# A change to a kernel

A Trainium2 kernel in Tile for eight cores. Each change is traced through the code before it is run; then its result is given, and at the end why.

## The inputs

From the reference program:

~~~python
kernel_name = 'mk_seq_preln_d1_jaxref_r8_a2981b'
_drawn_inputs = setup_float32
def setup_float32(seed: int=0):
    np.random.seed(seed)
    _w = jnp.asarray
    def _L0_attn_setup():
        import jax, jax.numpy as jnp
        import numpy as np
        D_K, D_MODEL, NUM_HEADS = (64, 128, 16)
        def _xavier(key, shape):
            fan_in, fan_out = (shape[-2], shape[-1])
            limit = float(np.sqrt(6.0 / (fan_in + fan_out)))
            return jax.random.uniform(key, shape, jnp.float32, -limit, limit)
        key = jax.random.key(0)
        kx, kq, kk, kv, ko = jax.random.split(key, 5)
        x = jax.random.normal(kx, (2, 256, D_MODEL), dtype=jnp.float32)
        w_q = _xavier(kq, (NUM_HEADS, D_MODEL, D_K))
        w_k = _xavier(kk, (NUM_HEADS, D_MODEL, D_K))
        w_v = _xavier(kv, (NUM_HEADS, D_MODEL, D_K))
        w_o = _xavier(ko, (NUM_HEADS * D_K, D_MODEL))
        return {'x': x, 'w_q': w_q, 'w_k': w_k, 'w_v': w_v, 'w_o': w_o}
    _L0_attn_in = _L0_attn_setup()
    def _L0_ffn_setup():
        import math
        import jax, jax.numpy as jnp
        import numpy as np
        B, S, D, F, E = (8, 256, 128, 512, 8)
        CAPACITY_FACTOR = 1.0
        key = jax.random.key(0)
        k1, k2, k3, k4 = jax.random.split(key, 4)
        x = jax.random.normal(k1, (B, S, D), dtype=jnp.float32)
        Wr = jax.random.normal(k2, (D, E), dtype=jnp.float32) * (1.0 / math.sqrt(D))
        W1 = jax.random.normal(k3, (E, D, F), dtype=jnp.float32) * (1.0 / math.sqrt(D))
        W2 = jax.random.normal(k4, (E, F, D), dtype=jnp.float32) * (1.0 / math.sqrt(F))
        return {'x': x, 'Wr': Wr, 'W1': W1, 'W2': W2}
    _L0_ffn_in = _L0_ffn_setup()
    _d = {'L0_attn_x': _L0_attn_in['x'], 'L0_attn_w_q': _L0_attn_in['w_q'], 'L0_attn_w_k': _L0_attn_in['w_k'], 'L0_attn_w_v': _L0_attn_in['w_v'], 'L0_attn_w_o': _L0_attn_in['w_o'], 'L0_ffn_Wr': _L0_ffn_in['Wr'], 'L0_ffn_W1': _L0_ffn_in['W1'], 'L0_ffn_W2': _L0_ffn_in['W2']}
    _x0 = _d['L0_attn_x']
    _d['L0_attn_x'] = jax.random.normal(jax.random.fold_in(jax.random.key(0), 1), (4, 1024, 128), dtype=_x0.dtype)
    del _x0
    return _d
def setup_float32(seed=0):
    import zlib
    import numpy as np
    out = dict(_drawn_inputs(seed))
    spreads = {}
    factors = {}
    for name, (base, spread) in spreads.items():
        noise = np.random.default_rng([zlib.crc32(name.encode()), seed]).standard_normal(out[name].shape)
        drawn = base * np.exp(spread * noise) if base else spread * noise
        out[name] = jnp.asarray(drawn.astype(out[name].dtype))
    for name, factor in factors.items():
        out[name] = (out[name] * factor).astype(out[name].dtype)
    return out
def setup_inputs():
    return {k: jnp.asarray(v).astype(jnp.bfloat16) for k, v in setup_float32(0).items()}
~~~

## The kernel

This version passes the check below. Parts that the changes do not touch are left out, as marked.

~~~python
import contextlib
import ml_dtypes
import numpy as np
import concourse.bass as bass
import concourse.tile as tile
from concourse import mybir
from concourse.libnrt import (
    PhysicalAddress,
    get_dma_mask_from_physical,
    logical_to_physical_core_id,
)
F32 = mybir.dt.float32
BF16 = mybir.dt.bfloat16
U32 = mybir.dt.uint32
ACTF = mybir.ActivationFunctionType
ALU = mybir.AluOpType
AX = mybir.AxisListType
POOL = mybir.EngineType.Pool
CHIP = [list(range(8))]
E_N = 8
S_BUFS, M_BUFS = 5, 3
CAP = 512.0
EPS = 1e-5
SHIFT, BIG, GATE = 20.0, 1e25, 12000.0
def input_shard_spec():
    return {"L0_attn_x": (("core_a", "core_b"), None, None)}
def route(arm, target_rank):
    rank = arm.logical % 8
    lg = arm.logical - rank + target_rank
    pd = logical_to_physical_core_id(lg, arm.node_id_4, trn_type="TRN2")
    pa = PhysicalAddress.from_phys(pd)
    mask = get_dma_mask_from_physical(arm.pa.phys, pd)
    return pa, mask
class Clocks:
    def __init__(self, m, s):
        self.pe = self.dve = self.act = 0
        self.m, self.s = [0] * m, [0] * s
        self.mi = self.si = self.none = 0
        self.exps_left = 64
        self.use_s = False
    def slot_free(self, kind):
        m = self.m[self.mi % len(self.m)]
        if kind == "any" and self.exps_left == 0:
            return min(m, self.s[self.si % len(self.s)])
        return m
    def do_task(self, start, cost, kind):
        self.pe = start + cost
        self.use_s = (
            kind == "any" and self.exps_left == 0
            and self.s[self.si % len(self.s)] < self.m[self.mi % len(self.m)]
        )
    def pick(self):
        if self.exps_left == 0 and self.act + 480 < self.dve + 598:
            return "act"
        return "dve"
    def hold(self):
        if self.use_s:
            ref = (self.s, self.si % len(self.s))
            self.si += 1
        else:
            ref = (self.m, self.mi % len(self.m))
            self.mi += 1
        ref[0][ref[1]] = 1e9
        return ref
    def release(self, ref, eng, cost):
        t = max(getattr(self, eng), self.pe + 200) + cost
        setattr(self, eng, t)
        ref[0][ref[1]] = t + 150
        return t + 150
    def evac(self, eng, cost):
        if eng == "none":
            t = self.pe + 200 + cost
            ref = self.hold()
            ref[0][ref[1]] = t
            return t
        return self.release(self.hold(), eng, cost)
    def qk_start(self, ready):
        n = len(self.s)
        f = [self.s[(self.si + i) % n] for i in range(4)]
        return max(self.pe, ready, f[0], f[1], max(f[2], f[3]) - 380)
    def do_qk(self, start, units=2):
        n = len(self.s)
        t = start + 110
        ends = []
        for _ in range(units):
            f = [(self.si + i) % n for i in range(2)]
            t = max(t, self.s[f[0]], self.s[f[1]]) + 264
            for k in f:
                self.act = max(self.act, t + 200) + 478
                self.s[k] = self.act + 150
            self.si += 2
            ends.append(self.act + 150)
            self.exps_left -= 1
        self.pe = t + 110
        return ends
def popcount(x):
    return bin(x).count("1")
def kernel(tc, ins, outs):
# ... lines 99 to 110 left out
    ):
        xt = cp.tile([128, 8, 128], BF16, name="xt")
# ... lines 113 to 120 left out
        wk = cp.tile([128, 8, 64], BF16, name="wk")
        wq = cp.tile([128, 8, 64], BF16, name="wq")
        wv = cp.tile([128, 8, 64], BF16, name="wv")
        for t, src in ((wk, wk_in), (wq, wq_in), (wv, wv_in)):
            nc.sync.dma_start(out=t[:], in_=src[bass.ds(spar * 8, 8), :, :].rearrange("h d k -> d h k"))
        wo = cp.tile([128, 4, 128], BF16, name="wo")
# ... lines 127 to 131 left out
        prevb = cp.tile([40, 129], BF16, name="prevb")
        nc.sync.dma_start(out=prevb[:], in_=tri[bass.ds(spid, 1), :, :].rearrange("o r m -> (o r) m"))
        wr = cp.tile([128, 8], BF16, name="wr")
        nc.sync.dma_start(out=wr[:], in_=wr_in[:, :])
        w1 = cp.tile([128, E_N, 512], BF16, name="w1")
        w2 = cp.tile([128, E_N, 4, 128], BF16, name="w2")
# ... lines 138 to 142 left out
        wka = cp.tile([128, 16, 64], BF16, name="wka")
        wqa = cp.tile([128, 16, 64], BF16, name="wqa")
        wva = cp.tile([128, 16, 64], BF16, name="wva")
        for t, src in ((wka, wk_in), (wqa, wq_in), (wva, wv_in)):
            nc.sync.dma_start(out=t[:], in_=src[:, :, :].rearrange("h d k -> d h k"))
        woa = cp.tile([128, 8, 128], BF16, name="woa")
        nc.sync.dma_start(out=woa[:], in_=wo_in[:, :].rearrange("(g p) d -> p g d", p=128))
        ppar = nc.gpsimd.partition_id() % 2
        ident = cp.tile([128, 128], BF16, name="ident")
# ... lines 152 to 156 left out
        vaug = [cp.tile([128, 8, 2, 65], BF16, name=f"vaug{i}") for i in range(4)]
        for v in vaug:
            nc.gpsimd.memset(v[:, :, :, 64:65], 1.0)
        lst = cp.tile([128, 128], BF16, name="lst")
# ... lines 161 to 165 left out
        iota8 = cp.tile([128, 8], U32, name="iota8")
        nc.gpsimd.iota(iota8[:], pattern=[[1, 8]], base=0, channel_multiplier=0, allow_small_or_imprecise_dtypes=True)
        epst = cp.tile([128, 1], F32, name="epst")
        nc.vector.memset(epst[:], EPS)
        sel = cp.tile([128, 5, 128], BF16, name="sel")
# ... lines 171 to 174 left out
        def after(inst, name):
            tc.add_manual_dep(
                inst.ins, name,
                mybir.DependencyInfo(mybir.DependencyClass.NoSync, mybir.DependencyReason.SCHED_ONLY),
            )
        gate = cp.tile([128, 1], F32, name="gate")
        sq = cp.tile([128, 2], F32, name="sq")
        ones = cp.tile([128, 128], F32, name="ones")
        nc.gpsimd.memset(ones[:], 1.0)
        def weight_norm(i, w):
            junk = wp.tile([128, 8, 16], BF16, name="junk")
            i = nc.scalar.activation(junk[:], w[:, :, 0:64:4], ACTF.Square, accum_out=sq[:, i:i + 1])
            after(i, last["xn3"])
        def set_gate():
            n = mslot([128, 1], F32, "norm")
            for i in range(2):
                nc.tensor.matmul(n, lhsT=ones[:], rhs=sq[:, i:i + 1], start=(i == 0), stop=(i == 1))
            nc.vector.tensor_scalar(gate[:], n, 0.25 * GATE, None, op0=ALU.is_lt)
        sim = Clocks(M_BUFS, S_BUFS)
        psend = cp.tile([128, 4, 128], BF16, name="psend")
        precv = cp.tile([128, 4, 128], BF16, name="precv")
        cnt_send = cp.tile([5, 8], BF16, name="cnt_send")
        cnt_recv = cp.tile([40, 8], BF16, name="cnt_recv")
        osend = cp.tile([128, 4, 128], BF16, name="osend")
        orecvA = cp.tile([128, 8, 2, 128], BF16, name="orecvA")
        orecvB = cp.tile([128, 8, 2, 128], BF16, name="orecvB")
        cnt_send2 = cp.tile([5, 8], BF16, name="cnt_send2")
        cnt_recv2 = cp.tile([40, 8], BF16, name="cnt_recv2")
        osend2 = cp.tile([128, 4, 128], BF16, name="osend2")
        orecv2 = cp.tile([128, 8, 4, 128], BF16, name="orecv2")
        okn = cp.tile([1, 1], F32, name="okn")
        flag = cp.tile([1, 1], mybir.dt.int32, name="flag")
        nc.gpsimd.memset(orecvA[:], 0.0)
        nc.gpsimd.memset(orecvB[:], 0.0)
        def mslot(shape, dt, name):
            if sim.use_s:
                t = psS.tile([128, 4, 128], F32, name="S", tag="S")
                return t[:] if len(shape) == 3 and shape[1] == 4 else t[:, :shape[1], :]
            return psM.tile(shape, dt, name=name, tag="M")[:]
        xn = cp.tile([128, 8, 128], BF16, name="xn")
        xnTt = cp.tile([128, 2, 512], BF16, name="xnT")
        xnT = [xnTt[:, i, :] for i in range(2)]
        xnTo = cp.tile([128, 512], BF16, name="xnTo")
        bown = cp.tile([128, 4, 128], F32, name="bown")
        base = [cp.tile([128, 2, 128], F32, name=f"base{j}") for j in range(4)]
        lnt = []
        for hf in range(2):
            lnt.append([
                cp.tile(shp, F32, name=f"ln{hf}{i}") for i, shp in enumerate(([128, 4, 6], [128, 4, 2], [128, 4], [128, 4], [128, 4]))
            ])
        def ln1_stats(hf, js):
            st = lnt[hf][0]
            for j in js:
                nc.vector.bn_stats(st[:, j, :], xt[:, 4 * hf + j, :])
        def ln1_rstd(hf):
            st, mv, lnv, rstd, nb = lnt[hf]
            for j in range(4):
                nc.vector.bn_aggr(mv[:, j, :], st[:, j, :])
            nc.scalar.activation(lnv[:], mv[:, :, 1], ACTF.Ln, bias=epst[:])
            nc.scalar.activation(rstd[:], lnv[:], ACTF.Exp, scale=-0.5)
# ... lines 235 to 247 left out
        def ln1_tp(hf):
            tp = mslot([128, 4, 128], BF16, "tp")
            for j in range(4):
                nc.tensor.transpose(tp[:, j, :], xn[:, 4 * hf + j, :], ident[:])
            nc.vector.tensor_copy(xnT[hf].rearrange("d (j p) -> d j p", j=4), tp)
        def ln1_base():
          for j in range(4):
            for hf in range(2):
                nc.gpsimd.tensor_tensor(base[j][:, hf], xt[:, 4 * hf + j], xn[:, 4 * hf + j], op=ALU.add)
        woc = cp.tile([128, 4, 128], BF16, name="woc")
        wom = cp.tile([128, 4], F32, name="wom")
        def centre_wo():
            i = nc.vector.tensor_reduce(wom[:], wo[:], axis=AX.X, op=ALU.add)
            after(i, last["part0"])
            nc.vector.tensor_scalar(wom[:], wom[:], 1.0 / 128, None, op0=ALU.mult)
            for g in range(4):
                i = nc.gpsimd.tensor_scalar(woc[:, g, :], wo[:, g, :], wom[:, g:g + 1], None, op0=ALU.subtract)
                after(i, last["pair0"])
        warm = cp.tile([128, 256], BF16, name="warm")
        nc.vector.memset(warm[:], 0.0)
        KT = [[cp.tile([128, 512], BF16, name=f"KT{i}_{c}") for c in range(2)] for i in range(4)]
        QT = [cp.tile([128, 2, 512], BF16, name=f"QT{i}") for i in range(4)]
        QL = [cp.tile([128, 2, 128], BF16, name=f"QL{i}") for i in range(4)]
        def hpw(w, hp):
            return w[:, 2 * hp:2 * hp + 2, :].rearrange("d h k -> d (h k)")
        def evac(eng, dst, src):
            if eng == "act":
                nc.scalar.copy(dst, src)
            else:
                nc.vector.tensor_copy(dst, src)
        def proj_kq(w, hp, dst, hf, eng="dve"):
            ps = mslot([128, 512], F32, "pj")
            nc.tensor.matmul(ps, lhsT=hpw(w, hp), rhs=xnT[hf], start=True, stop=True)
            if w is wk:
                nc.vector.tensor_scalar(dst, ps, gate[:], None, op0=ALU.mult)
            else:
                evac(eng, dst, ps)
        def proj_v(hp, hf, eng="dve"):
            ps = mslot([128, 4, 128], F32, "pv")
            for j in range(4):
                nc.tensor.matmul(
                    ps[:, j, :], lhsT=xnT[hf][:, 128 * j:128 * j + 128], rhs=hpw(wv, hp), start=True, stop=True
                )
            evac(eng, vaug[hp][:, 4 * hf:4 * hf + 4, :, 0:64], ps.rearrange("p j (h k) -> p j h k", h=2))
        def last_q(hp):
            nc.gpsimd.tensor_copy(QL[hp][:, 0, :], QT[hp][:, bass.ds(ppar, 1), 384:512].rearrange("p o c -> p (o c)"))
            nc.gpsimd.tensor_copy(QL[hp][:, 1, :], QT[hp][:, bass.ds(1 - ppar, 1), 384:512].rearrange("p o c -> p (o c)"))
        rdy = {}
        def proj_task(hp, parts):
            for kind, hf in parts:
                yield 0, 264
                if kind == "k":
                    proj_kq(wk, hp, KT[hp][hf][:], hf)
                elif kind == "q":
                    proj_kq(wq, hp, QT[hp][:, hf, :], hf)
                else:
                    proj_v(hp, hf)
                rdy[kind, hp, hf] = sim.evac("dve", 598)
                if kind == "q" and ("q", hp, 1 - hf) in rdy:
                    last_q(hp)
        zb = [cp.tile([128, 512], BF16, name=f"zb{i}") for i in range(8)]
        rcs = cp.tile([128, 8, 8], F32, name="rcs")
        def qcols(hp, qb):
            if qb % 4 == 3:
                return QL[hp][:, qb // 4, :]
            return QT[hp][:, qb // 4, 128 * (qb % 4):128 * (qb % 4) + 128]
        def qk(hp, qb, kh):
            q = qcols(hp, qb)
            p = wp.tile([128, 2, 4, 128], BF16, name="P", tag="P", bufs=16)
            s = [psS.tile([128, 4, 128], F32, name="S", tag="S") for _ in range(2)]
# ... lines 318 to 327 left out
        def pv_mms(o, hp, kh, p):
            for i in range(2):
                for k in range(4):
                    nc.tensor.matmul(
                        o[:, i, :], lhsT=p[:, i, k, :], rhs=vaug[hp][:, 4 * kh + k, i, :],
                        start=(kh == 0 and i == 0 and k == 0), stop=(kh == 1 and k == 3), skip_group_check=True,
                    )
        def pv_norm(o, hp, qb):
            rc = rcs[:, qb, 2 * hp:2 * hp + 2]
            nc.vector.reciprocal(rc, o[:, :, 64])
            i = nc.vector.tensor_tensor(
                zb[qb][:, 128 * hp:128 * hp + 128].rearrange("p (i k) -> p i k", i=2),
                o[:, :, 0:64], rc[:, :, None].to_broadcast([128, 2, 64]), op=ALU.mult,
            )
            last["pvn"] = i.ins.name
        oks = cp.tile([128, 8], F32, name="oks")
        okb = cp.tile([128, 8], BF16, name="okb")
        def in_range(dst, qb, also):
            sums = rcs[:, qb, :]
            t = wp.tile([128, 8], F32, name="rng")
            u = wp.tile([128, 8], F32, name="rng2")
            nc.gpsimd.tensor_scalar(t[:], sums, BIG, None, op0=ALU.is_le)
            nc.gpsimd.tensor_scalar(u[:], sums, 1.0 / BIG, None, op0=ALU.is_ge)
            nc.gpsimd.tensor_tensor(t[:], t[:], also, op=ALU.mult)
            nc.gpsimd.tensor_tensor(dst, t[:], u[:], op=ALU.mult)
        part = [cp.tile([128, 2, 128], F32, name=f"part{j}") for j in range(3)]
        OH = cp.tile([128, 4, 8], BF16, name="OH")
        hres = cp.tile([128, 4, 128], F32, name="hres")
        hpre = cp.tile([128, 4, 128], F32, name="hpre")
        ysb = [cp.tile([128, 128], F32, name=f"ysb{j}") for j in range(4)]
        zrdy = {}
        zT3 = cp.tile([128, 4, 128], BF16, name="zT3")
        hT3 = cp.tile([128, 128], BF16, name="hT3")
        hc = cp.tile([128, 2, 128], BF16, name="hc")
        def pre_last():
            st = wp.tile([128, 6], F32, name="st2")
            mv = wp.tile([128, 2], F32, name="mv2")
            hcf = cp.tile([128, 128], F32, name="hcf")
            nc.vector.bn_stats(st[:], hpre[:, 3, :])
            nc.vector.bn_aggr(mv[:], st[:])
            nc.gpsimd.tensor_tensor(hcf[:], hpre[:, 3, :], mv[:, 0:1].to_broadcast([128, 128]), op=ALU.subtract)
            nc.gpsimd.tensor_copy(hc[:, 0, :], hcf[:])
            nc.gpsimd.tensor_tensor(hc[:, 1, :], hcf[:], hc[:, 0, :], op=ALU.subtract)
        def z_attn(qb, then=None):
            yield max(zrdy[qb]), 264
            tp = mslot([128, 4, 128], BF16, "ztp")
            for g in range(4):
                nc.tensor.transpose(tp[:, g, :], zb[qb][:, 128 * g:128 * g + 128], ident[:])
            zT = wp.tile([128, 4, 128], BF16, name="zT")
            nc.vector.tensor_copy(zT[:], tp)
            r = sim.evac("dve", 331)
            yield r, 264
            a = mslot([128, 128], F32, "attn")
            for g in range(4):
                nc.tensor.matmul(a, lhsT=zT[:, g, :], rhs=wo[:, g, :], start=(g == 0), stop=(g == 3))
            j, hf = qb % 4, qb // 4
            if j < 3:
                i = nc.vector.tensor_copy(part[j][:, hf, :], a)
                last.setdefault("part0", i.ins.name)
            else:
                nc.vector.tensor_copy(psend[:, 3, :], a)
            r = sim.evac("dve", 200)
            if then is not None:
                then(r)
        def exact():
            pa = psM.tile([128, 4, 128], F32, name="fa", tag="M")[:]
            pb = psM.tile([128, 4, 128], F32, name="fb", tag="M")[:]
# ... lines 395 to 397 left out
            h2 = fp.tile([128, 128], BF16, name="fh2")
            ysbx = fp.tile([128, 4, 128], F32, name="fy")
            qT = fp.tile([64, 4, 128], BF16, name="fqT")
            kT = fp.tile([64, 2, 512], BF16, name="fkT")
            vt = fp.tile([128, 8, 64], BF16, name="fv")
            pr = fp.tile([128, 2, 512], BF16, name="fpr")
            pT = fp.tile([128, 8, 128], BF16, name="fpT")
            zt = fp.tile([128, 64, 64], BF16, name="fz")
            m2 = fp.tile([128, 2], F32, name="fm2")
            nm = fp.tile([128, 1], F32, name="fnm")
            s2 = fp.tile([128, 2], F32, name="fs2")
            rs = fp.tile([128, 1], F32, name="frs")
            at = lambda t, i: t[:, bass.ds(i, 1), :].rearrange("p o d -> p (o d)")
            def transposes(src):
                for k in range(8):
                    nc.tensor.matmul(ps[k // 4][:, k % 4, :], lhsT=src(k), rhs=ident[:], start=True, stop=True)
                for hf in range(2):
                    nc.vector.tensor_copy(pT[:, 4 * hf:4 * hf + 4, :], ps[hf])
            with tc.For_i(0, 16) as h:
# ... lines 417 to 427 left out
                with tc.For_i(0, 4) as j:
                    for hf in range(2):
                        nc.tensor.matmul(fl(ps[hf]), lhsT=at(qT, j), rhs=kT[:, hf, :], start=True, stop=True)
                        nc.vector.tensor_reduce(m2[:, hf:hf + 1], fl(ps[hf]), axis=AX.X, op=ALU.max)
                    nc.vector.tensor_scalar(nm[:], m2[:, 0:1], m2[:, 1:2], -0.125, op0=ALU.max, op1=ALU.mult)
                    for hf in range(2):
                        nc.scalar.activation(
                            pr[:, hf, :], fl(ps[hf]), ACTF.Exp, bias=nm[:], scale=0.125, accum_out=s2[:, hf:hf + 1]
                        )
                    transposes(lambda k: pr[:, k // 4, 128 * (k % 4):128 * (k % 4) + 128])
                    for k in range(8):
                        nc.tensor.matmul(
                            pa[:, 0, 0:64], lhsT=pT[:, k, :], rhs=vt[:, k, :], start=(k == 0), stop=(k == 7)
                        )
                    nc.vector.tensor_tensor(rs[:], s2[:, 0:1], s2[:, 1:2], op=ALU.add)
                    nc.vector.reciprocal(rs[:], rs[:])
                    nc.vector.tensor_scalar(at(zt, j * 16 + h), pa[:, 0, 0:64], rs[:], None, op0=ALU.mult)
            h2Tf = fp.tile([128, 128], BF16, name="fh2T")
            ohf = fp.tile([128, 8], F32, name="fohf")
            hsf = fp.tile([128, 4, 128], BF16, name="fhs")
            with tc.For_i(0, 4) as j:
                transposes(lambda k: fl(zt[:, bass.ds(j * 16 + 2 * k, 2), :]))
                for k in range(8):
                    nc.tensor.matmul(pa[:, 0, :], lhsT=pT[:, k, :], rhs=woa[:, k, :], start=(k == 0), stop=(k == 7))
                nc.vector.tensor_tensor(at(hres, j), pa[:, 0, :], at(bown, j), op=ALU.add)
                mean, rstd = ln_rstd(fp, at(hres, j))
                nc.vector.tensor_scalar(h2[:], at(hres, j), mean, rstd, op0=ALU.subtract, op1=ALU.mult)
                nc.tensor.matmul(pb[:, 0, :], lhsT=h2[:], rhs=ident[:], start=True, stop=True)
                nc.vector.tensor_copy(h2Tf[:], pb[:, 0, :])
                nc.tensor.matmul(pa[:, 0, 0:8], lhsT=h2Tf[:], rhs=wr[:], start=True, stop=True)
                lgs = fp.tile([128, 8], F32, name="lgs")
                nc.vector.tensor_copy(lgs[:], pa[:, 0, 0:8])
                mx = onehot(fp, j, lgs[:], ohf[:])
                list(weight(fp, j, lgs[:], mx, ohf[:]))
                acc = at(ysbx, j)
                nc.vector.memset(acc, 0.0)
                with tc.For_i(0, E_N) as e:
                    for t in range(4):
                        nc.tensor.matmul(
                            pa[:, t, :], lhsT=w1v[:, bass.ds(e, 1), t, :].rearrange("d o p -> d (o p)"),
                            rhs=h2Tf[:], start=True, stop=True,
                        )
                    nc.scalar.activation(hsf[:], pa, ACTF.Relu)
                    for t in range(4):
                        nc.tensor.matmul(
                            pb[:, 0, :], lhsT=hsf[:, t, :], rhs=w2[:, bass.ds(e, 1), t, :].rearrange("p o d -> p (o d)"),
                            start=(t == 0), stop=(t == 3),
                        )
                    nc.vector.scalar_tensor_tensor(
                        acc, pb[:, 0, :], ohf[:, bass.ds(e, 1)], acc, op0=ALU.mult, op1=ALU.add
                    )
            own = fp.tile([5, 8], BF16, name="fown")
            counts(pb[:, 0, 0:8], own)
            nc.gpsimd.tensor_tensor(cnt_send2[:], own[:], orecv2[0:5, 0, 0, 0:8], op=ALU.add)
            exchange_counts(cnt_recv2, cnt_send2, s_cnt2)
            rk = pa[:, 0, 0:32].rearrange("p (j e) -> p j e", j=4)
            ranks_own(rk)
            ranks_prev(rk, cnt_recv2)
            kp = fp.tile([128, 4, 8], F32, name="fkp")
            nc.vector.scalar_tensor_tensor(kp[:], rk, CAP, OHp[:], op0=ALU.is_lt, op1=ALU.mult)
            nc.vector.tensor_reduce(cf[:], kp[:], axis=AX.X, op=ALU.add)
            for j in range(4):
                nc.vector.scalar_tensor_tensor(
                    osend2[:, j, :], ysbx[:, j, :], cf[:, j:j + 1], hres[:, j, :], op0=ALU.mult, op1=ALU.add
                )
            gather(slice(0, 4), osend2, orecv2, s_out2)
        def fallback():
            n = mslot([128, 8], F32, "nok")
            nc.tensor.matmul(n[0:1, :], lhsT=prevb[:, 128:129], rhs=cnt_recv[:], start=True, stop=True)
            nc.vector.tensor_reduce(okn[:], n[0:1, :], axis=AX.X, op=ALU.min)
            nc.vector.tensor_scalar(flag[:], okn[:], 1023.5, None, op0=ALU.is_lt)
            val = nc.values_load(
                flag[0:1, 0:1], min_val=0, max_val=1,
                skip_runtime_bounds_check_because="the flag is the result of a comparison",
            )
            with tc.If(val != 0, preferred_fallthrough_block=True):
                exact()
        def ln_rstd(pool, h, behind=None):
            st = pool.tile([128, 6], F32, name="st2")
            mv = pool.tile([128, 2], F32, name="mv2")
            nc.vector.bn_stats(st[:], h)
            nc.vector.bn_aggr(mv[:], st[:])
            return mv[:, 0:1], rstd_of(pool, mv, behind)
        def rstd_of(pool, mv, behind=None):
            lnv = pool.tile([128, 1], F32, name="lnv2")
            rstd = pool.tile([128, 1], F32, name="rstd2")
            i = nc.scalar.activation(lnv[:], mv[:, 1:2], ACTF.Ln, bias=epst[:])
            if behind is not None:
                after(i, behind)
            nc.scalar.activation(rstd[:], lnv[:], ACTF.Exp, scale=-0.5)
            return rstd[:]
        def onehot(pool, j, lg, ohf):
            mx = pool.tile([128, 8], F32, name="mx")
            nc.vector.max(mx[:], lg)
            mi = pool.tile([128, 8], U32, name="mi")
            nc.vector.max_index(mi[:], mx[:], lg)
            blk = OH[:, j:j + 1, :] if isinstance(j, int) else OH[:, bass.ds(j, 1), :]
            blk = blk.rearrange("p o e -> p (o e)")
            nc.vector.tensor_tensor(blk, iota8[:], mi[:, 0:1].to_broadcast([128, 8]), op=ALU.is_equal)
            eng = nc.vector if pool is fp else nc.gpsimd
            eng.tensor_copy(ohf, blk)
            return mx[:, 0:1]
        def weight(pool, j, lg, mx, ohf, scale=None):
            nmx = pool.tile([128, 1], F32, name="nmx")
            nc.vector.tensor_scalar(nmx[:], mx, -1.0 if scale is None else scale, None if scale is None else -1.0,
                                    op0=ALU.mult, **({} if scale is None else {"op1": ALU.mult}))
            ex = pool.tile([128, 8], F32, name="ex")
            se = pool.tile([128, 1], F32, name="se")
            nc.scalar.activation(
                ex[:], lg, ACTF.Exp, bias=nmx[:], scale=1.0 if scale is None else scale, accum_out=se[:]
            )
            yield
            pb = pool.tile([128, 1], F32, name="prob")
            nc.vector.reciprocal(pb[:], se[:])
            blk = OHp[:, j:j + 1, :] if isinstance(j, int) else OHp[:, bass.ds(j, 1), :]
            blk = blk.rearrange("p o e -> p (o e)")
            if scale is None:
                nc.vector.tensor_scalar(blk, ohf, pb[:], None, op0=ALU.mult)
            else:
                nc.vector.tensor_scalar(blk, ohf, pb[:], scale, op0=ALU.mult, op1=ALU.mult)
        def moe(j, hready):
            yield hready - 300, 0, None
            i = nc.vector.tensor_tensor(hres[:, j, :], hpre[:, j, :], precv[:, j, :], op=ALU.add)
            after(i, last["pvn"])
            mean, rstd = ln_rstd(wp, hres[:, j, :], last["exp"])
            h2 = wp.tile([128, 128], BF16, name="h2")
            nc.vector.tensor_scalar(h2[:], hres[:, j, :], mean, rstd, op0=ALU.subtract, op1=ALU.mult)
            sim.act += 290 if sim.exps_left else 0
            yield max(hready + 2000, sim.act + 1700), 66
            tp = mslot([128, 128], BF16, "h2tp")
            nc.tensor.transpose(tp, h2[:], ident[:])
            h2T = wp.tile([128, 128], BF16, name="h2T", bufs=3)
            nc.vector.tensor_copy(h2T[:], tp)
            hT_ready = sim.evac("dve", 130)
            yield hT_ready, 30
            lg = mslot([128, 8], F32, "lg")
            nc.tensor.matmul(lg, lhsT=h2T[:], rhs=wr[:], start=True, stop=True)
            lgs = wp.tile([128, 8], F32, name="lgs")
            nc.vector.tensor_copy(lgs[:], lg)
            sim.evac("dve", 75)
            ohf = wp.tile([128, 8], F32, name="ohf", bufs=3)
            mx = onehot(wp, j, lgs[:], ohf[:])
            list(weight(wp, j, lgs[:], mx, ohf[:]))
            sim.dve += 400
            sim.act += 290
            if j == 2:
                last["h2T"], last["ohf"] = h2T, ohf
            else:
                add(30 + j, experts(j, h2T, hT_ready, ohf))
        def combine(j):
            nc.vector.scalar_tensor_tensor(
                osend[:, j, :], ysb[j][:], cf[:, j:j + 1], hres[:, j, :], op0=ALU.mult, op1=ALU.add
            )
        def experts(j, h2T, hT_ready, ohf):
            hs, hsr = {}, {}
            def up_mms(e, ps):
                for t in range(4):
                    nc.tensor.matmul(ps[:, t, :], lhsT=w1v[:, e, t, :], rhs=h2T[:], start=True, stop=True)
                hs[e] = wp.tile([128, 4, 128], BF16, name="hs", tag="hs", bufs=18)
            def up(e):
                ps = mslot([128, 4, 128], F32, "hT")
                up_mms(e, ps)
                eng = sim.pick()
                if eng == "act":
                    nc.scalar.activation(hs[e][:], ps, ACTF.Relu)
                else:
                    nc.vector.tensor_scalar(hs[e][:], ps, 0.0, None, op0=ALU.max)
                hsr[e] = sim.evac(eng, 598 if eng == "dve" else 480)
            def select(e, i, y):
                acc = ysb[j][:]
                if e + i == 0:
                    nc.vector.tensor_scalar(acc, y[:, 0, :], ohf[:, 0:1], None, op0=ALU.mult)
                else:
                    nc.vector.scalar_tensor_tensor(
                        acc, y[:, i, :], ohf[:, e + i:e + i + 1], acc, op0=ALU.mult, op1=ALU.add
                    )
            def down_mms(e, i, y):
                for t in range(4):
                    nc.tensor.matmul(
                        y[:, i, :], lhsT=hs[e + i][:, t, :], rhs=w2[:, e + i, t, :],
                        start=(t == 0), stop=(t == 3),
                    )
            def down(e):
                y = mslot([128, 2, 128], F32, "y")
                for i in range(2):
                    down_mms(e, i, y)
                for i in range(2):
                    select(e, i, y)
                sim.evac("dve", 526)
            last["rest"] = (up_mms, down_mms, select)
            last["hs1"] = hs
            order = ["u0", "u1", "u2", "d0", "u3", "u4", "d2", "u5", "u6"]
            if j == 0:
                order += ["d4", "u7", "d6"]
            for o in order:
                e = int(o[1])
                if o[0] == "u":
                    yield hT_ready, 264, "any"
                    up(e)
                else:
                    yield hsr[e + 1], 528, "any"
                    down(e)
        cf = cp.tile([128, 4], F32, name="cf")
        OHp = cp.tile([128, 4, 8], F32, name="OHp")
        bc = lambda ap, n: ap[:, None, :].to_broadcast([ap.shape[0], n, 8])
        def counts(cps, dst):
            for j in range(4):
                nc.tensor.matmul(cps, lhsT=sel[:, j, :], rhs=OH[:, j, :], start=(j == 0), stop=False)
            nc.tensor.matmul(cps, lhsT=sel[:, 4, :], rhs=okb[:], start=False, stop=True)
            nc.vector.tensor_copy(dst[:], cps[0:5, :])
        def ranks_own(rk):
            for j in range(4):
                nc.tensor.matmul(
                    rk, lhsT=lst[:], rhs=bc(OH[:, j, :], 4), start=(j == 0), stop=False, skip_group_check=True
                )
                if j < 3:
                    nc.tensor.matmul(
                        rk[:, j + 1:4, :], lhsT=ident[:], rhs=bc(OH[:, j, :], 3 - j),
                        start=False, stop=False, skip_group_check=True,
                    )
        def ranks_prev(rk, recv):
            nc.tensor.matmul(
                rk, lhsT=prevb[:, 0:128], rhs=bc(recv[:], 4), start=False, stop=True, skip_group_check=True
            )
        def tail(pair2, rest):
            pe, dve, act = nc.tensor, nc.vector, nc.scalar
            hm = wp.tile([128, 8, 128], BF16, name="hm")
            M = lambda shape, name, dt=F32: psM.tile(shape, dt, name=name, tag="M")[:]
            S = lambda: psS.tile([128, 4, 128], F32, name="S", tag="S")[:]
            hs = {}
            for _ in pair2:
                pass
            p0, p1 = P.pop((3, 3, 0)), P.pop((3, 3, 1))
            up1, down1, select1 = rest
            def attnT(g):
                pe.matmul(aT, lhsT=woc[:, g, :], rhs=zT3[:, g, :], start=(g == 0), stop=(g == 3), skip_group_check=True)
            def relu(h, u, eng):
                if eng == "act":
                    act.activation(h[:], u, ACTF.Relu)
                else:
                    dve.tensor_scalar(h[:], u, 0.0, None, op0=ALU.max)
            def up(j, e, eng="act"):
                u = S()
                for t in range(4):
                    pe.matmul(
                        u[:, t, :], lhsT=w1v[:, e, t, :], rhs=last["h2T"][:] if j == 2 else hm[:, e, :],
                        start=True, stop=True,
                    )
                hs[j, e] = wp.tile([128, 4, 128], BF16, name="hs", tag="hs", bufs=18)
                relu(hs[j, e], u, eng)
            ys = {}
            def down2(e):
                if e % 2 == 0:
                    ys[2] = M([128, 2, 128], "y")
                ys[2, e] = ys[2][:, e % 2, :]
                for t in range(4):
                    pe.matmul(ys[2, e], lhsT=hs[2, e][:, t, :], rhs=w2[:, e, t, :], start=(t == 0), stop=(t == 3))
            def down3(e):
                if e == 0:
                    ys[3] = M([128, 128], "y")
                for t in range(4):
                    pe.matmul(
                        ys[3], lhsT=hs[3, e][:, t, :], rhs=w2[:, e, t, :],
                        start=(e == 0 and t == 0), stop=(e == 7 and t == 3),
                    )
            def select2(e):
                w, acc = last["ohf"][:, e:e + 1], ysb[2][:]
                if e == 0:
                    dve.tensor_scalar(acc, ys[2, 0], w, None, op0=ALU.mult)
                else:
                    dve.scalar_tensor_tensor(acc, ys[2, e], w, acc, op0=ALU.mult, op1=ALU.add)
            def mask(half):
                m = S()
                for e in range(4):
                    pe.matmul(
                        m[:, e, :], lhsT=OH[:, 3, 4 * half + e:4 * half + e + 1].to_broadcast([128, 128]),
                        rhs=ident[:], start=True, stop=True,
                    )
                dve.tensor_tensor(
                    hm[:, 4 * half:4 * half + 4, :], m, hT3[:, None, :].to_broadcast([128, 4, 128]), op=ALU.mult
                )
            def keep(js):
                dve.scalar_tensor_tensor(kp[:, js, :], rk[:, js, :], CAP, OHp[:, js, :], op0=ALU.is_lt, op1=ALU.mult)
                dve.tensor_reduce(cf[:, js], kp[:, js, :], axis=AX.X, op=ALU.add)
            u1 = S()
            up1(7, u1)
            relu(last["hs1"][7], u1, "act")
            y4 = S()
            down1(4, 0, y4)
# ... lines 717 to 746 left out
            ohf = wp.tile([128, 8], F32, name="ohf", bufs=3)
# ... lines 748 to 751 left out
            lgs = wp.tile([128, 8], F32, name="lgs")
            act.copy(lgs[:], lg)
            select1(6, 0, y6)
            counts(M([128, 8], "cps"), cnt_send)
# ... lines 756 to 765 left out
            select2(0)
            st = wp.tile([128, 6], F32, name="st2")
            mv = wp.tile([128, 2], F32, name="mv2")
            dve.bn_stats(st[:], hres[:, 3, :])
            select2(1)
            dve.bn_aggr(mv[:], st[:])
            down2(2)
            up(2, 6)
            rstd = rstd_of(wp, mv)
            down2(3)
            up(2, 7)
            select2(2)
            up(3, 0)
            select2(3)
            rk = S().rearrange("p a b -> p (a b)")[:, 0:32].rearrange("p (j e) -> p j e", j=4)
            ranks_own(rk)
            down2(4)
            up(3, 1)
            ranks_prev(rk, cnt_recv)
            down2(5)
            kp = cp.tile([128, 4, 8], F32, name="kp")
            keep(slice(0, 3))
            wts = weight(wp, 3, lgs[:], mx, ohf[:], rstd)
            next(wts)
            combine(0)
            combine(1)
            gather(slice(0, 2), osend, orecvA, s_outA)
            next(wts, None)
            select2(4)
            keep(slice(3, 4))
            up(3, 2)
            select2(5)
            up(3, 3)
            down2(6)
            up(3, 4)
            down2(7)
            select2(6)
            select2(7)
            combine(2)
            send(osend[:, 2, :], lambda r: orecvB[:, r, 0, :], orecvB[:], s_outB)
            up(3, 5)
            down3(0)
            up(3, 6)
            down3(1)
            up(3, 7)
            for e in range(2, 8):
                down3(e)
            dve.scalar_tensor_tensor(osend[:, 3, :], ys[3], cf[:, 3:4], hres[:, 3, :], op0=ALU.mult, op1=ALU.add)
            send(osend[:, 3, :], lambda r: orecvB[:, r, 1, :], orecvB[:], s_outC)
            store(slice(2, 4), osend, orecvB)
        PA = 4
        with tc.collective(
            replica_groups=CHIP,
            shared_outs=[precv[:], cnt_recv[:], orecvA[:], orecvB[:], cnt_recv2[:], orecv2[:]],
            sems=PA + 6,
        ) as cc:
            s_cnt, s_outA, s_outB, s_outC, s_cnt2, s_out2 = cc.sems[PA:PA + 6]
            def send_pair(j):
                n = None
                for arm in tc.SwitchCoreId([POOL], n=256):
                    rank = arm.logical % 8
                    pa, mask = route(arm, rank ^ 1)
                    n = popcount(mask) if n is None else n
                    assert n == popcount(mask)
                    cc.remote_dma(
                        precv[:, j, :], psend[:, j, :], remote_sem=cc.sems[j],
                        pid=pa.pnc, routing_id=pa.rid, dma_engine_mask=mask,
                    )
                cc.wait_inc(cc.sems[j], n, acquire=[precv[:]])
            def exchange_counts(recv, send, sem):
                inc = cc.remote_dma_broadcast_einops(
                    recv[:], send[:], remote_sem=sem, repeat="R p f -> S (R p) f"
                )
                cc.wait_inc(sem, inc, acquire=[recv[:]])
            ov = out[:, :, :].rearrange("b s d -> (b s) d").rearrange("(r p j) d -> p r j d", r=8, j=4)
            def send(src, dst, rv, sem):
                for arm in tc.SwitchCoreId([POOL], n=256):
                    rank = arm.logical % 8
                    if rank == 0:
                        cnt = 0
                        for r in range(1, 8):
                            lg = arm.logical + r
                            ps_ = logical_to_physical_core_id(lg, arm.node_id_4, trn_type="TRN2")
                            cnt += popcount(get_dma_mask_from_physical(ps_, arm.pa.phys))
                        cc.wait_inc(sem, cnt, acquire=[rv])
                    else:
                        pa, mask = route(arm, 0)
                        cc.remote_dma(
                            dst(rank), src, remote_sem=sem, pid=pa.pnc, routing_id=pa.rid, dma_engine_mask=mask
                        )
            def store(js, src, rv):
                i = nc.sync.dma_start(out=ov[:, 0, js], in_=src[:, js, :])
                after(nc.sync.dma_start(out=ov[:, 1:8, js], in_=rv[:, 1:8]), i.ins.name)
            def gather(js, src, rv, sem):
                send(src[:, js, :], lambda r: rv[:, r], rv[:], sem)
                store(js, src, rv)
            tasks = []
            def add(prio, gen):
                try:
                    tasks.append([prio, gen, next(gen)])
                except StopIteration:
                    pass
                tasks.sort(key=lambda t: t[0])
            def pair_done(j):
                def go(r):
                    o = lambda t, r: t[:, bass.ds(r, 1), :].rearrange("p o d -> p (o d)")
                    nc.gpsimd.tensor_copy(psend[:, j, :], o(part[j], 1 - ppar))
                    i = nc.gpsimd.tensor_tensor(hpre[:, j, :], o(part[j], ppar), o(base[j], ppar), op=ALU.add)
                    send_pair(j)
                    for b in (j,) if j < 2 else (2, 3):
                        nc.gpsimd.tensor_copy(bown[:, b, :], o(base[b], ppar))
                    if j == 1:
                        last["pair0"] = i.ins.name
                        centre_wo()
                    if j == 0:
                        nc.gpsimd.tensor_copy(xnTo[:], o(xnTt, ppar))
                    add(22, moe(j, r + 1500))
                return go
            def last_pre(r):
                send_pair(3)
                nc.gpsimd.tensor_tensor(hpre[:, 3, :], bown[:, 3, :], precv[:, 3, :], op=ALU.add)
                pre_last()
            then = {4: pair_done(0), 5: pair_done(1), 6: pair_done(2), 7: last_pre}
            units = [(0, 0, 0), (0, 1, 0), (0, 2, 0), (0, 0, 1), (0, 1, 1), (0, 2, 1), (0, 4, 0), (0, 4, 1)]
            seq = [(1, (0, 4, 1)), (2, (0, 4)), (3, (0, 4)), (2, (1,)), (3, (1,))]
            seq += [(hp, (5,)) for hp in range(4)] + [(hp, (2,)) for hp in range(1, 4)]
            seq += [(hp, (qb,)) for qb in (6, 7, 3) for hp in range(4)]
            for hp, qbs in seq:
                for qb in qbs:
                    units += [(hp, qb, 0), (hp, qb, 1)]
            P, eprev = {}, {}
            with tc.manual_schedule(engines={mybir.EngineType.PE, mybir.EngineType.DVE}):
                wps = psS.tile([128, 4, 128], F32, name="S", tag="S")
                def keep_warm(n):
                    for _ in range(n):
                        nc.tensor.matmul(
                            wps[:, 0:2, :].rearrange("p a b -> p (a b)"), lhsT=warm[:, 0:128], rhs=warm[:],
                            start=True, stop=True,
                        )
                keep_warm(16)
                ln1_stats(0, range(4))
                ln1_rstd(0)
                ln1_stats(1, range(3))
                ln1_norm(0, range(3))
                weight_norm(0, wk)
                weight_norm(1, wq)
                ln1_stats(1, [3])
                ln1_rstd(1)
                ln1_tp(0)
                keep_warm(2)
                set_gate()
                proj_kq(wk, 0, KT[0][0][:], 0, "dve")
                proj_kq(wq, 0, QT[0][:, 0, :], 0, "act")
                keep_warm(3)
                ln1_norm(1, [0, 1, 2])
                rdy["k", 0, 0] = rdy["q", 0, 0] = 0
                ends = sim.do_qk(0, 3)
                for u in units[:2]:
                    P[u] = qk(*u)
                ln1_tp(1)
                P[units[2]] = qk(*units[2])
                for u, e in zip(units[:3], ends):
                    eprev[u] = e
                sim.pe += 220
                sim.mi += 5
            nc.gpsimd.tensor_scalar(oks[:], ones[:, 0:8], gate[:], None, op0=ALU.mult)
            ln1_base()
            stack = contextlib.ExitStack()
            stack.enter_context(tc.manual_schedule(engines={mybir.EngineType.PE}))
            if True:
                pend = []
                def unit_ready(u):
                    hp, qb, kh = u
                    k = [("k", hp, kh)] + [("q", hp, h) for h in ((0, 1) if qb % 4 == 3 else (qb // 4,))]
                    return max(rdy[x] if x in rdy else 1e12 for x in k)
                def pv_ready(hp):
                    return max(rdy.get(("v", hp, h), 1e12) for h in range(2))
                def pv_task(hp, qb, ready):
                    p0, p1 = P.pop((hp, qb, 0)), P.pop((hp, qb, 1))
                    yield max(ready[1], pv_ready(hp)), 528
                    o = mslot([128, 2, 65], F32, "O")
                    pv_mms(o, hp, 0, p0)
                    pv_mms(o, hp, 1, p1)
                    pv_norm(o, hp, qb)
                    zrdy.setdefault(qb, []).append(sim.evac("dve", 290))
                    n = len(zrdy[qb])
                    if qb != 3 and n == 4:
                        in_range(oks[:], qb, oks[:])
                        add(10 if qb == 7 else 20, z_attn(qb, then.get(qb)))
                sim.dve = sim.pe + 500
                add(5, proj_task(0, [("k", 1), ("q", 1)]))
                add(5.1, proj_task(1, [("k", 0), ("q", 0)]))
                add(5.2, proj_task(0, [("v", 0), ("v", 1)]))
                add(5.3, proj_task(1, [("k", 1), ("q", 1), ("v", 0), ("v", 1)]))
                for hp in range(2, 4):
                    add(5.4 + 2 * (hp - 2), proj_task(hp, [("k", 0), ("q", 0), ("k", 1), ("q", 1)]))
                    add(8 + 0.1 * hp, proj_task(hp, [("v", 0), ("v", 1)]))
                ui = 3
                while ui < len(units):
                    for it in list(pend):
                        if pv_ready(it[0]) < 1e12:
                            pend.remove(it)
                            add(7 if it[1] == 3 else 7.8 if it[1] in (0, 4) else 8, pv_task(*it))
                    best = None
                    if ui < len(units):
                        grp = units[ui:ui + (1 if ui == 3 else 2)]
                        st = sim.qk_start(max(unit_ready(u) for u in grp))
                        if st < 1e11:
                            best = (st, None)
                    if best is None or best[0] > sim.pe + 40:
                        for t in tasks:
                            r0 = t[2][0]() if callable(t[2][0]) else t[2][0]
                            st = max(sim.pe, r0, sim.slot_free(t[2][2] if len(t[2]) > 2 else "m"))
                            if best is None or (best[0] > sim.pe + 40 and st < best[0] - 40):
                                best = (st, t)
                    st, t = best
                    if t is None:
                        ends = sim.do_qk(st, len(grp))
                        for u, e in zip(grp, ends):
                            P[u] = qk(*u)
                            eprev[u] = e
                            if u[2] == 1:
                                pend.append((u[0], u[1], (eprev[u[0], u[1], 0], e)))
                        ui += len(grp)
                        if ui == len(units):
                            stack.close()
                    else:
                        hi = tc.high_priority() if t[0] in (7, 10, 23, 24, 25) else contextlib.nullcontext()
                        sim.do_task(st, t[2][1], t[2][2] if len(t[2]) > 2 else "m")
                        with hi:
                            try:
                                t[2] = next(t[1])
                            except StopIteration:
                                tasks.remove(t)
            for it in pend:
                if it[:2] != (3, 3):
                    add(8, pv_task(*it))
            pair2 = [t for t in tasks if t[1].__name__ == "pv_task"]
            if len(pair2) > 1:
                for t in pair2[:-1]:
                    tasks.remove(t)
                    for _ in t[1]:
                        pass
            while len(tasks) > 1:
                t = next(t for t in tasks if t is not pair2[-1])
                tasks.remove(t)
                for _ in t[1]:
                    pass
            with tc.manual_schedule(
                engines={mybir.EngineType.PE, mybir.EngineType.DVE, mybir.EngineType.Activation}
            ):
                tail(pair2[-1][1], last["rest"])
            fallback()
~~~

## The check

Each version is built for the chip and then run in the instruction-level simulator with its race detector on. The run must end, and the outputs must be finite and agree with the reference within bounds. A version can fail by a data race, a semaphore race, a deadlock, NaN or inf, wrong values, a read of memory that it has not written, or a refusal by the build. The simulator fills memory that was never written with NaN and refuses most reads of bytes that still belong to an earlier tile. Tile gives a tile its slot at its first write; tiles of one tag take their slots in the order in which the code first writes them, while other ready work may be reordered; a deadlock over slots is found when the kernel is built.

## Change 1, to the kernel above

~~~diff
--- before.py
+++ after.py
@@ -888,8 +888,8 @@
             then = {4: pair_done(0), 5: pair_done(1), 6: pair_done(2), 7: last_pre}
             units = [(0, 0, 0), (0, 1, 0), (0, 2, 0), (0, 0, 1), (0, 1, 1), (0, 2, 1), (0, 4, 0), (0, 4, 1)]
             seq = [(1, (0, 4, 1)), (2, (0, 4)), (3, (0, 4)), (2, (1,)), (3, (1,))]
-            seq += [(hp, (5,)) for hp in range(4)] + [(hp, (2,)) for hp in range(1, 4)]
-            seq += [(hp, (qb,)) for qb in (6, 7, 3) for hp in range(4)]
+            seq += [(hp, (5,)) for hp in range(4)] + [(hp, (6,)) for hp in range(4)] + [(hp, (2,)) for hp in range(1, 4)]
+            seq += [(hp, (qb,)) for qb in (7, 3) for hp in range(4)]
             for hp, qbs in seq:
                 for qb in qbs:
                     units += [(hp, qb, 0), (hp, qb, 1)]
~~~

### Trace

1. The diff has one hunk, in the `seq` lists. The four `(hp, (6,))` entries move from after the `(hp, (2,))` entries to before them, and the loop over `(6, 7, 3)` becomes one over `(7, 3)`. No tile, tag, shape or semaphore is named. What moves is the order of the tasks built from the units: `qk`, `pv_task`, `z_attn`, and through `then` the callbacks that read `part`, `base`, `psend` and `hpre`.

2. Count of units. Old tail: qb 5 (8 units), qb 2 for hp 1 to 3 (6), then 6, 7, 3 (8 each). New tail: qb 5 (8), qb 6 (8), qb 2 (6), 7 (8), 3 (8). Both total 38, after the same 8 + 14 = 22 units, giving 60. Each (hp, qb, kh) still occurs once, since (0,2,0) and (0,2,1) are in the first list. The final group is still (3,3,0), (3,3,1), so `P.pop((3, 3, 0))` in `tail` finds its tiles.

3. Are the operands of qb 6 ready earlier? `qcols(hp, 6)` returns `QT[hp][:, 1, 256:384]`, and `unit_ready` requires `("q", hp, 1)`. The qb 5 units just before use the same half for every hp, and both kh of K. This closes without a stall.

4. What hangs on the completion of qb 6? `then = {4: pair_done(0), 5: pair_done(1), 6: pair_done(2), 7: last_pre}`. `z_attn(qb)` writes `part[j][:, hf, :]` with `j, hf = qb % 4, qb // 4`. For qb 2 that is `part[2][:, 0, :]`; for qb 6 it is `part[2][:, 1, :]`. At the end of `z_attn(6)`, `then(r)` calls `go`.

5. Reads in `go` for j = 2: `nc.gpsimd.tensor_copy(psend[:, j, :], o(part[j], 1 - ppar))`, then `hpre[:, j, :]` from `o(part[j], ppar)`. Whatever the parity, one of the two reads half 0. With ppar 0 it is the `hpre` addition; with ppar 1 it is the copy to `psend`. Both halves must therefore be written before `go` is traced.

6. The unchanged pairs: qb 0 precedes qb 4 for each hp, and qb 1 precedes qb 5. `last_pre` needs only qb 7, whose result goes to `psend[:, 3, :]`, with qb 3 finished in `tail`. For those, the second half is last.

7. Could the scheduler still emit `z_attn(2)` before `z_attn(6)`? `add(... 20, z_attn(...))` runs when `n == 4`. For qb 6 the fourth is pv (3,6); for qb 2 it is pv (3,2), whose units come three two-unit groups later. Both pv tasks have priority 8, and `tasks.sort` is stable, so (3,6) stands ahead of (3,2), with the earlier `eprev` time. Hence `z_attn(6)` is added first.

8. Could `z_attn(2)` overtake between its two yields? Both have priority 20 and slot kind "m"; `z_attn(6)` stands earlier in the list. A later entry replaces it only with `st < best[0] - 40`. Its first ready time is `max(zrdy[6])`, earlier than that of qb 2; its second is `r`, set by an evacuation emitted earlier on the modelled Vector clock, which only grows. The drain loops also take the earliest listed task to its end. No overtaking is found.

9. So `go(2)` is traced before any write to `part[2][:, 0, :]`. Does anything else write those bytes? `part = [cp.tile([128, 2, 128], F32, ...)]` has no memset in the printed lines, and the only writer is the `tensor_copy` in `z_attn`. The later copy for qb 2 becomes a write after the Pool read, so dependency tracking holds it behind that read and cannot repair it.

10. What value is read? The tile already has its slot, from the write by `z_attn(6)`. Half 0 of it is never-written memory, filled with NaN. On ppar 1 cores NaN enters `psend[:, 2, :]`, which `send_pair(2)` sends to the partner's `precv`; on ppar 0 cores it enters `hpre[:, 2, :]`. `hres[:, 2, :]` adds both, so layer norm and the output rows of j = 2 carry NaN.

11. Deadlock: the Pool read waits only for the qb 6 copy, and the later qb 2 write waits on that read. That makes no cycle. `h2T` and `ohf` have three buffers and j 0 to 2 use three before `tail`.

12. Forecast: the unwritten half of `part[2]` is met on every core and every schedule found, before anything else. It can be reported as the read itself or as the NaN it yields; since such memory is filled with NaN and the tile does own its slot, NaN on the way is the likelier report.

Verdict before the run: it produces NaN or inf (chance of passing: 3 in 100).

### Result

The version read memory that it had not written, or went out of bounds.

~~~text
concourse.bass_interp.WorkerFailure: Worker process crashed during simulation: 3 (exit code 1), 4 (exit code 1)
Worker 3 raised RuntimeError: Attempt to read data for sbuf tensor part2_238 (id: 94) accessed memory that's uninitialized
(The other workers' errors are in this exception's `raised`, and on stderr.)
~~~

## Trying a fix

Steps 4, 5 and 9 found this fault: `part2_238` in the message is `part[2]`, read by `go` for j = 2 after qb 6 while half 0 awaits qb 2. The callback must hang on qb 2, now the later one; pairs 0 and 1 keep their order.

~~~diff
--- before.py
+++ after.py
@@ -886,5 +886,5 @@
                 nc.gpsimd.tensor_tensor(hpre[:, 3, :], bown[:, 3, :], precv[:, 3, :], op=ALU.add)
                 pre_last()
-            then = {4: pair_done(0), 5: pair_done(1), 6: pair_done(2), 7: last_pre}
+            then = {4: pair_done(0), 5: pair_done(1), 2: pair_done(2), 7: last_pre}
             units = [(0, 0, 0), (0, 1, 0), (0, 2, 0), (0, 0, 1), (0, 1, 1), (0, 2, 1), (0, 4, 0), (0, 4, 1)]
             seq = [(1, (0, 4, 1)), (2, (0, 4)), (3, (0, 4)), (2, (1,)), (3, (1,))]
~~~

By steps 7 and 8 `z_attn(6)` is traced before `z_attn(2)`, so both halves of `part[2]` are written when `go` reads them. The last qb 2 unit stands where the last qb 6 unit stood, eight units ahead of the end of qb 7, so `last_pre` should still find `bown[:, 3, :]` written. The send count stays the same. The residual risk is `z_attn(7)` at priority 10 overtaking the callback, or a slot order shifted by the modelled clocks. Chance of passing: 88 in 100.

The patched version passed the check.

The run confirms that, with the callback keyed to qb 2, the check passes; the patched version was not run on a chip. It cures the fault and keeps the new unit order. It gives up starting the pair 2 exchange at the end of qb 6. The callback still rests on list order, as do keys 4 and 5 and the read of `bown[:, 3, :]` by `last_pre`; a guard on both halves would suit the three pair callbacks, and `last_pre` would need one on the copy that `pair_done(2)` makes into `bown[:, 3, :]`.

## Why change 1 failed

A callback that reads two results may be traced only after the later of their writers. Tile takes its dependencies from the accesses in the order in which the code traces them, so it cannot put a read behind a write traced afterwards. Before the change, only the order of the `seq` lists, with qb 2 ahead of qb 6, protected these reads.

A chip (not run) would be harmed: whatever bytes lay there would enter `hres[:, 2, :]` on the cores whose `ppar` is 0, through their own `hpre` and through the partner's `psend`.

The trace in hindsight. Steps 4, 5, 7, 8 and 9 decide the case and hold, but the predicted report was not the one given. Step 12, "NaN on the way is the likelier report": the simulator refused the read itself, so the spread of NaN in step 10 was never run.

Step 10, "`hres[:, 2, :]` adds both": both unwritten inputs meet on the cores whose `ppar` is 0. A core whose `ppar` is 1 adds half 1 from its own `part[2]` and half 1 from its partner.

Step 2, "8 + 14 = 22 units, giving 60": the first `seq` line gives 6 + 4 + 4 + 2 + 2 = 18, so 26 and 64, matching `exps_left = 64`. Its conclusion about the last group stands.

Step 6, "`last_pre` needs only qb 7": it also reads `bown[:, 3, :]`, which `pair_done(2)` writes through `(2, 3)`.

The refusal fits steps 7 and 8: `z_attn(2)` did not overtake. The claim of every core was not shown by the run; two workers are listed, and one error printed.

To carry over. When a change reorders work items whose callback is keyed to one item but reads results of two, check that the keyed item is still traced last, because Tile's dependencies follow the traced order and cannot move a later write before the read.
